# A change to a kernel

A Trainium2 kernel in raw Bass. Each change is traced through the code before it is run; then its result is given, and at the end why.

## The inputs

The reference program's inputs, by name, type and shape:

~~~text
x: float32 [8, 256, 512]
ctx_512: float32 [8, 256, 128]
L0_attn_w_in: float32 [2048, 512]
L0_attn_w_out: float32 [512, 1024]
L0_attn_conv_w: float32 [1024, 1, 4]
L0_attn_conv_b: float32 [1024]
L0_attn_D: float32 [1024]
L0_xattn_Wq: float32 [512, 512]
L0_xattn_Wkv_expand: float32 [1024, 128]
L0_xattn_Wout: float32 [512, 512]
L0_ffn_W_router: float32 [512, 8]
L0_ffn_We_gate: float32 [8, 512, 352]
L0_ffn_We_up: float32 [8, 512, 352]
L0_ffn_We_down: float32 [8, 352, 512]
L0_ffn_Ws_gate: float32 [512, 704]
L0_ffn_Ws_up: float32 [512, 704]
L0_ffn_Ws_down: float32 [704, 512]
~~~

## The kernel

This version passes the check below. Parts that the changes do not touch are left out, as marked.

~~~python
from contextlib import ExitStack
import concourse.bass as bass
from concourse import mybir
F32 = mybir.dt.float32
F32R = mybir.dt.float32r
BF16 = mybir.dt.bfloat16
I32 = mybir.dt.int32
U32 = mybir.dt.uint32
ALU = mybir.AluOpType
ACT = mybir.ActivationFunctionType
AX_X = mybir.AxisListType.X
P = 128
B, S, D = 8, 256, 512
T = B * S
GT = 512
GROUPS = T // GT
GB = GT // S
TILES = GT // P
DC = D // P
# ... lines 20 to 40 left out
def moments(dve, x, ln, step, base, var_done):
    for k in range(ln.n + 3):
        moments_step(dve, x, ln, k, step, base, var_done)
def moments_step(dve, x, ln, k, step, base, var_done):
    n, s = ln.n, ln.stats
    if 0 <= k < n:
        dve.bn_stats(s[:, k], x[:, k]).then_inc(step, 1)
    if k == n:
        dve.wait_ge(step, base + n)
        dve.tensor_tensor(ln.sum[:], s[:, :, 1], s[:, :, 4], ALU.add).then_inc(step, 1)
        dve.tensor_tensor(ln.diff[:], s[:, :, 1], s[:, :, 4], ALU.subtract).then_inc(step, 1)
        dve.tensor_tensor(ln.sq[:], s[:, :, 2], s[:, :, 5], ALU.add).then_inc(step, 1)
    if k == n + 1:
        dve.wait_ge(step, base + n + 3)
        dve.tensor_scalar(ln.mean[:], ln.sum[:], 0.5, None, ALU.mult).then_inc(step, 1)
        dve.tensor_scalar(ln.sq_eps[:], ln.sq[:], 1.0 / D, EPS, ALU.mult, ALU.add).then_inc(step, 1)
        dve.scalar_tensor_tensor(ln.diff_sq[:], ln.diff[:], 0.25, ln.diff[:], ALU.mult, ALU.mult).then_inc(step, 1)
    if k == n + 2:
# ... lines 59 to 65 stand in the diff
        def sem(name):
            return ctx.enter_context(nc.semaphore(name))
        w_raw = sb("a_w_raw", [P, 2, 1024])
# ... lines 69 to 71 left out
        wo_hi = sb("a_wo_hi", [P, JC, D], F32R)
        wo_lo = sb("a_wo_lo", [P, JC, D], F32R)
# ... lines 74 to 84 left out
        xt = sb("a_xt", [P, TILES, D])
        ps_proj = ctx.enter_context(nc.psum_tensor("a_ps_proj", [P, 2, 2, GT], F32))
        ps_out = ctx.enter_context(nc.psum_tensor("a_ps_out", [P, TILES, D], F32))
        w_loaded = [sem("a_w_loaded_even"), sem("a_w_loaded_odd")]
        w_hi_done = sem("a_w_hi_done")
        w_lo_done = sem("a_w_lo_done")
        consts_loaded = sem("a_consts_loaded")
        x_loaded = sem("a_x_loaded")
        xt_loaded = sem("a_xt_loaded")
# ... lines 94 to 99 stand in the diff
        tap_step = sem("a_tap_step")
        conv_done = sem("a_conv_done")
# ... lines 102 to 107 left out
        ln_step = sem("a_ln_step")
        ln_const = sem("a_ln_const")
        var_done = sem("a_var_done")
# ... lines 111 to 126 left out
        def _(sp):
            for c in range(DC):
                sp.dma_start(x_raw[:, c], x_t[0][:, c]).then_inc(chunk_loaded[c], 16)
                if c == 0:
                    sp.dma_start(w_raw[:, 0], w_in[0]).then_inc(w_loaded[0], 16)
# ... lines 132 to 134 left out
            for u in range(1, W_UNITS):
# ... lines 136 to 138 left out
                sp.dma_start(w_raw[:, u % 2], src).then_inc(w_loaded[u % 2], 16)
            sp.wait_ge(first_lo_done, DC)
            with sp.Fori(0, GROUPS - 1) as g:
                sp.wait_ge(x1_ready, TILES * g)
                sp.dma_start(xt[:], x_tok[bass.ds(g, 1)].rearrange("o p t d -> p (o t) d")).then_inc(xt_loaded, 16)
                sp.wait_ge(x_lo_done, g)
                sp.dma_start(x_raw[:], x_t[bass.ds(g + 1, 1)].rearrange("o p c t -> p (o c) t")).then_inc(x_loaded, 16)
            sp.wait_ge(x1_ready, TILES * (GROUPS - 1))
            sp.dma_start(xt[:], x_tok[GROUPS - 1]).then_inc(xt_loaded, 16)
            for u in range(W_UNITS, ALL_UNITS):
                sp.wait_ge(w_lo_done, u - 1)
                sp.dma_start(w_raw[:, u % 2], following[u - W_UNITS][0]).then_inc(w_loaded[u % 2], 16)
            sp.wait_ge(x1_stored, 16)
            sp.dma_start(xt_next[:], x1_dram[0]).then_inc(xt_loaded, 16)
            sp.dma_start(ctx_next[:], ctx_t[0]).then_inc(xt_loaded, 16)
            sp.wait_ge(xt_loaded, 16 * (GROUPS + 2))
        @block.gpsimd
        def _(pool):
# ... lines 157 to 159 left out
            def root(g):
                pool.wait_ge(ln_const, 1)
                pool.wait_ge(var_done, g + 1)
                pool.tensor_tensor(ln.rstd[:], ln.var[:], ln.power[:], ALU.pow).then_inc(rstd_done, 1)
            pool.memset(ln.power[:], -0.5).then_inc(ln_const, 1)
            def split_w(u):
                pool.wait_ge(w_hi_done, u + 1)
# ... lines 167 to 170 left out
            pool.memset(ident[:], 0.0).then_inc(ln_const, 1)
# ... lines 172 to 174 left out
            with pool.Fori(0, GROUPS - 1) as g:
# ... lines 176 to 178 left out
                pool.dma_start(x1_dram[bass.ds(g, 1)].rearrange("o p t d -> p (o t) d"), x1[:]).then_inc(x1_stored, 16)
            for u in range(W_UNITS, ALL_UNITS):
                split_w(u)
            pool.wait_ge(x1_stored, 16 * (GROUPS - 1))
# ... lines 183 to 275 left out
        def _(pe):
            pe.wait_ge(first_lo_done, DC)
            with pe.Fori(0, GROUPS) as g:
                pe.wait_ge(x_lo_done, g)
                for j in range(JC):
                    pe.wait_ge(w_lo_done, j + 1)
                    for side, free in ((0, conv_done), (1, gate_free)):
                        pe.wait_ge(free, JC * g + j + 1)
                        for c in range(DC):
                            mm = three_pass(pe, ps_proj[:, j % 2, side], wi_hi[:, j, c, side], wi_lo[:, j, c, side],
# ... lines 286 to 289 left out
                for j in range(JC):
                    pe.wait_ge(h_lo_done, JC * g + j + 1)
                    for t in range(TILES):
                        mm = three_pass(pe, ps_out[:, t], h_hi[:, j, t * P:(t + 1) * P], h_lo[:, j, t * P:(t + 1) * P],
# ... lines 294 to 312 left out
def cross_attention(nc, x1_dram, ctx_t, weights, x2_dram, left_ln, ident, xt, c_raw, res, ln):
    with ExitStack() as ctx:
        def sb(name, shape, dt=F32):
            return ctx.enter_context(nc.sbuf_tensor("b_" + name, shape, dt))
        def sem(name):
            return ctx.enter_context(nc.semaphore("b_" + name))
# ... lines 319 to 337 left out
        ps_pj = ctx.enter_context(nc.psum_tensor("b_ps_pj", [P, 2, 512], F32))
        ps_s = ctx.enter_context(nc.psum_tensor("b_ps_s", [P, 2, 512], F32))
        ps_t = ctx.enter_context(nc.psum_tensor("b_ps_t", [P, 2, 512], F32))
        ps_o = ctx.enter_context(nc.psum_tensor("b_ps_o", [P, 2, 512], F32))
        consts = sem("consts")
        zeros = sem("zeros")
        xt_loaded = sem("xt_loaded")
# ... lines 345 to 348 left out
        x_ready = sem("x_ready")
# ... lines 350 to 374 left out
        ln_step = sem("ln_step")
        var_done = sem("var_done")
# ... lines 377 to 379 left out
        CONSTS = 6
# ... lines 381 to 391 left out
        def _(sp):
# ... lines 393 to 395 left out
            def load(dram, g, into, done):
                sp.dma_start(into, dram[g] if isinstance(g, int) else dram[bass.ds(g, 1)].rearrange("o p t d -> p (o t) d"))\
                    .then_inc(done, 16)
            def load_next(g):
                sp.wait_ge(x_ready, DC * g + DC)
                load(x1_dram, g + 1, xt[:], xt_loaded)
                sp.wait_ge(c_lo_done, g + 1)
                src = ctx_t[g + 1] if isinstance(g, int) else ctx_t[bass.ds(g + 1, 1)].rearrange("o p t -> p (o t)")
                sp.dma_start(c_raw[:], src).then_inc(c_loaded, 16)
            def store(g):
                sp.wait_ge(x2_ready, TILES * g + TILES)
                dst = x2_dram[g] if isinstance(g, int) else x2_dram[bass.ds(g, 1)].rearrange("o p t d -> p (o t) d")
                sp.dma_start(dst, res[:]).then_inc(x2_stored, 16)
            load_next(0)
            load(x1_dram, 0, res[:], res_loaded)
            with sp.Fori(1, LAST) as g:
                load_next(g)
                store(g - 1)
                sp.wait_ge(x2_stored, 16 * g)
                load(x1_dram, g, res[:], res_loaded)
# ... lines 416 to 421 stand in the diff
            pool.memset(ln.power[:], -0.5).then_inc(consts, 1)
            pool.wait_ge(consts, 2)
            for c in (0, 2):
                pool.affine_select(out=mask[:, c * P:(c + 1) * P], in_=mask[:, c * P:(c + 1) * P], compare_op=ALU.is_ge,
                                   fill=MASKED, base=0, pattern=[[-1, P]], channel_multiplier=1).then_inc(consts, 1)
            pool.memset(k[:], 0.0).then_inc(consts, 1)
            pool.memset(v[:, 2:TILES], 0.0).then_inc(consts, 1)
# ... lines 429 to 431 left out
            def attend(g, root, more):
                for n in range(GH):
# ... lines 434 to 438 left out
                    if root and n == ROOT:
                        pool.wait_ge(var_done, g)
                        pool.tensor_tensor(ln.rstd[:], ln.var[:], ln.power[:], ALU.pow).then_inc(rstd_done, 1)
# ... lines 442 to 451 left out
        def _(act):
            act.preload_act_table_set("exp_and_others")
            def context(g):
                act.wait_ge(c_loaded, 16 * g)
                act.wait_ge(v_ready, DC * g)
                act.activation(c_hi[:], c_raw[:], ACT.Copy).then_inc(c_hi_done, 1)
            def turned(g, c):
                act.wait_ge(x_ready, DC * g + c + 1)
                act.activation(x_hi[:, c], ps_pj[:, c % 2], ACT.Copy).then_inc(x_hi_done, 1)
# ... lines 461 to 488 left out
            act.wait_ge(consts, CONSTS - 1)
# ... lines 490 to 574 left out
        def _(pe):
            pe.sem_inc(pv_done, BANKS)
            def turn(g, c):
                if c == 0:
                    pe.wait_ge(xt_loaded, 16 * g)
                if c >= BANKS:
                    pe.wait_ge(x_lo_done, DC * g + c - BANKS + 1)
                elif not (isinstance(g, int) and g == 0):
                    pe.wait_ge(out_added, DC * (g - 1) + c + BANKS + 1)
                for t in range(TILES):
                    mm = pe.transpose(ps_pj[:, c % 2, t * P:(t + 1) * P], xt[:, t, c * P:(c + 1) * P], ident[:])
                mm.then_inc(x_ready, 1)
            def query(g, c):
# ... lines 588 to 590 left out
                for j in range(DC):
                    mm = three_pass(pe, ps_pj[:, c % 2], wq_hi[:, j, c * P:(c + 1) * P], wq_lo[:, j, c * P:(c + 1) * P],
# ... lines 593 to 609 left out
            def group(g, more):
# ... lines 611 to 613 left out
                for n in range(STEPS):
                    if n < GH:
                        b, c, h = seq(n)
                        pe.wait_ge(max_done, GH * g + n + 1)
                        for u in range(2):
                            qs = slice(b * S + u * P, b * S + (u + 1) * P)
                            ks = slice(b * S, b * S + (u + 1) * P)
                            mm = pe.matmul(ps_s[:, n % 2, u * P:(1 + 2 * u) * P], q[:, c, qs], k[:, c, h, ks],
# ... lines 622 to 624 left out
                    if 0 <= m < GH:
                        pe.wait_ge(norm_done, GH * g + m + 1)
                        pe.wait_ge(pt_free, GH * g + m + 1)
                        for u in range(3):
                            mm = pe.transpose(ps_t[:, m % 2, u * P:(u + 1) * P], pr[:, m % 4, u * P:(u + 1) * P], ident[:])
                        mm.then_inc(pt_ready, 1)
                    m = n - AHEAD - 1
                    if 0 <= m < GH:
# ... lines 633 to 637 left out
                        for u, out, keys in ((0, o[:, 0:S], slice(0, S)), (1, o[:, P:S], slice(S, 3 * P))):
                            mm = pe.matmul(out, v[:, b * GB + u, c, h], pt[:, m % 2, keys],
# ... lines 640 to 650 left out
                for t in range(TILES):
# ... lines 652 to 655 left out
                    for c in range(DC):
                        mm = three_pass(pe, ps_pj[:, t % 2], a_hi[:, c, t * P:(t + 1) * P], a_lo[:, c, t * P:(t + 1) * P],
# ... lines 658 to 672 left out
E_N = 8
DE = 352
DS = 704
E_UNITS = (P, P, DE - 2 * P)
# ... lines 677 to 679 left out
SLOTS = 512
E_TILES = (2 * T + E_N * (SLOTS - 1)) // SLOTS
BLOCKS = SLOTS // P
NB = E_TILES * BLOCKS
NT = T // P
# ... lines 685 to 691 left out
S_PARTS = DC + 4
class Shared:
    def __init__(self, sb, sem):
        U = S_UNITS
# ... lines 696 to 699 left out
        self.x_ready = sem("s_x_ready")
        self.x_hi_done = sem("s_x_hi_done")
        self.x_lo_done = sem("s_x_lo_done")
        self.h_ready = sem("s_h_ready")
# ... lines 704 to 719 left out
    def block(self, sb, psum):
        U = S_UNITS
# ... lines 722 to 729 left out
        self.ps_out = psum("s_ps_out", [P, 2, D], F32)
    BANKS = 2
    U = S_UNITS
    def begin(self, dve):
        dve.sem_inc(self.x_lo_done, self.BANKS)
        dve.sem_inc(self.out_free, self.BANKS)
    def turn(self, pe, xt, ident, n, c):
        pe.wait_ge(self.x_lo_done, DC * n + c + 1)
        for t in range(TILES):
            mm = pe.transpose(self.ps_x[:, c % 2, t * P:(t + 1) * P], xt[:, t, c * P:(c + 1) * P], ident[:])
        mm.then_inc(self.x_ready, 1)
    def x_round(self, act, n, c):
        act.wait_ge(self.x_ready, DC * n + c + 1)
        act.activation(self.x_hi[:, c], self.ps_x[:, c % 2], ACT.Copy).then_inc(self.x_hi_done, 1)
    def x_rest(self, dve, n, c):
# ... lines 745 to 763 stand in the diff
        act.activation(self.sg[rows, u % 2], self.ps_h[0:rows.stop - rows.start, u % 2, 0], ACT.Silu)\
            .then_inc(self.silu_done, 1)
# ... lines 766 to 768 left out
        act.activation(self.h_hi[rows, u], self.hf[rows, u % 2], ACT.Copy).then_inc(self.h_hi_done, 1)
    def up(self, dve, n, u):
        rows = S_ROWS[u]
        dve.wait_ge(self.silu_done, self.U * n + u + 1)
        dve.wait_ge(self.h_lo_done, self.U * n + max(0, u - 1))
        dve.tensor_tensor(self.hf[rows, u % 2], self.ps_h[rows, u % 2, 0 if u == self.U - 1 else 1], self.sg[rows, u % 2],
                          ALU.mult).then_inc(self.h_done, 1)
        dve.wait_ge(self.h_hi_done, self.U * n + u + 1)
        dve.tensor_tensor(self.h_lo[rows, u], self.hf[rows, u % 2], self.h_hi[rows, u].bitcast(F32), ALU.subtract)\
            .then_inc(self.h_lo_done, 1)
    def down(self, pe, n, t):
        pe.wait_ge(self.out_free, TILES * n + t + 1)
        for u, rows in enumerate(S_ROWS):
            pe.wait_ge(self.h_lo_done, self.U * n + u + 1)
            mm = three_pass(pe, self.ps_out[:, t % 2], self.h_hi[rows, u, t * P:(t + 1) * P],
                            self.h_lo[rows, u, t * P:(t + 1) * P], self.dn_hi[rows, u], self.dn_lo[rows, u],
                            u == 0, u == self.U - 1)
        mm.then_inc(self.out_done, 1)
    def add(self, dve, res, n, t):
# ... lines 788 to 800 stand in the diff
        w_hi = sb("w_hi", [P, DC, P], F32R)
        w_lo = sb("w_lo", [P, DC, P], F32R)
        lg_t = sb("lg_t", [E_N, T])
        int_a = sb("int_a", [P, P], I32)
        rank8 = sb("rank8", [P, NT, E_N])
# ... lines 806 to 808 left out
        tile_no = sb("tile_no", [P, E_TILES, E_N])
        keep = sb("keep", [P, E_N, NT])
        unit = sb("unit", [P, E_N])
        lg = sb("lg", [P, NT, E_N])
        pr = sb("pr", [P, NT, E_N])
# ... lines 814 to 841 left out
        consts = sem("consts")
        iotas = sem("iotas")
        loaded = [sem("loaded_even"), sem("loaded_odd")]
        w_loaded = sem("w_loaded")
        w_hi_done = sem("w_hi_done")
# ... lines 847 to 849 left out
        part_lo_done = sem("part_lo_done")
        ln_step = sem("ln_step")
        var_done = sem("var_done")
# ... lines 853 to 855 left out
        padded = sem("padded")
# ... lines 857 to 866 left out
        counted = sem("counted")
        hot_done = sem("hot_done")
# ... lines 869 to 881 stand in the diff
                _, _, rows, cols, src = parts[k]
                dst = w_part[rows, k % 2, 0:cols]
# ... lines 884 to 893 stand in the diff
            sp.wait_ge(x2_ready, TILES)
            sp.dma_start(x2_dram[LAST], kept[:]).then_inc(x2_stored, 16)
            for g in range(2, GROUPS):
                sp.wait_ge(shared.x_ready, DC * (g - 1))
# ... lines 898 to 905 stand in the diff
            sp.wait_ge(expert_known, 1)
            e = sp.value_load(rt.expert_of[0:1, 0:1], min_val=0, max_val=E_N - 1)
            load_expert(sp, e, we_gate_up, we_down, raw, expert_loaded, expert_loaded)
            sp.wait_ge(expert_loaded, 48)
        @block.gpsimd
        def _(pool):
            pool.memset(before[:], 1.0).then_inc(consts, 1)
            pool.memset(ones[:], 1.0).then_inc(consts, 1)
            pool.memset(w_hi[:].bitcast(F32), 0.0).then_inc(consts, 1)
            pool.memset(w_lo[:].bitcast(F32), 0.0).then_inc(consts, 1)
            pool.memset(keep[:], 1.0).then_inc(consts, 1)
            pool.memset(unit[:], 1.0).then_inc(consts, 1)
            pool.wait_ge(var_done, 1)
            pool.tensor_tensor(ln.rstd[:], ln.var[:], ln.power[:], ALU.pow).then_inc(rstd_done, 1)
            pool.wait_ge(consts, 6)
            pool.affine_select(out=before[:], in_=before[:], compare_op=ALU.is_gt, fill=0.0, base=0,
                               pattern=[[1, P]], channel_multiplier=-1).then_inc(consts, 1)
            pool.memset(keep[:, :, 0:1], 0.0).then_inc(consts, 1)
# ... lines 924 to 941 left out
            for k, (hi, lo, rows, cols, _) in enumerate(parts):
                pool.wait_ge(part_hi_done, k + 1)
                if rows.start:
                    pool.wait_ge(part_lo_done, k)
                pool.tensor_tensor(lo, w_part[rows, k % 2, 0:cols], hi.bitcast(F32), ALU.subtract).then_inc(part_lo_done, 1)
            pool.wait_ge(token_known, 1)
            for b in range(BLOCKS):
                pool.indirect_dma_start(xg[:, b], None, x2_rows,
                                        bass.IndirectOffsetOnAxis(ap=rt.token_of[:, b:b + 1], axis=0)).then_inc(x_gathered, 16)
            pool.wait_ge(x_gathered, 16 * BLOCKS)
# ... lines 952 to 960 stand in the diff
                act.activation(hi, w_part[rows, k % 2, 0:cols], ACT.Copy).then_inc(part_hi_done, 1)
            for g in range(GROUPS):
                for c in range(DC):
# ... lines 964 to 969 stand in the diff
                    if (g, c) in PARTS_AT:
                        split_part(PARTS_AT[g, c])
            act.wait_ge(lg_chunk, DC * GROUPS)
            act.activation(lg_t[:, LAST * GT:T], ps_l[0:E_N, LAST % 2], ACT.Copy).then_inc(lg_read, 1)
            act.wait_ge(sub_done, 1)
            act.activation(pr[:], lg[:], ACT.Exp).then_inc(exp_done, 1)
            for u in range(Shared.U):
                shared.gate(act, 0, u)
                if DC + u < S_PARTS:
                    split_part(DC + u)
        @block.vector
        def _(dve):
            steps = [0]
            def link(ins):
# ... lines 984 to 1000 stand in the diff
                return row.rearrange("p (t o) -> p t o", o=1).broadcast_to([P, NT, E_N])
            dve.wait_ge(iotas, 10)
            dve.wait_ge(turned, 1)
            logits = ps_logits.rearrange("p (t e) -> p t e", e=E_N)
# ... lines 1005 to 1010 left out
            shared.up(dve, 0, 0)
            for k in range(2):
                w = rt.weight[:, k]
                link(dve.tensor_reduce(w, pr[:], AX_X, ALU.max))
                link(dve.tensor_tensor(cand[:], pr[:], each(w), ALU.is_equal))
                link(dve.tensor_tensor(cand[:], cand[:], rank8[:], ALU.mult))
                link(dve.tensor_reduce(best[:], cand[:], AX_X, ALU.max))
# ... lines 1018 to 1025 stand in the diff
            total = ps_total.rearrange("p (t e) -> p e t", e=E_N)
            link(dve.tensor_copy(tot[:], total))
            link(dve.tensor_tensor_scan(run[:].rearrange("p e t -> p (e t)"), keep[:].rearrange("p e t -> p (e t)"),
                                        tot[:].rearrange("p e t -> p (e t)"), 0.0, ALU.mult, ALU.add))
            link(dve.tensor_scalar(tiles_i[:], run[:, :, NT - 1], float(SLOTS - 1), None, ALU.add))
# ... lines 1031 to 1037 stand in the diff
                                   ends[:].rearrange("p (o e) -> p o e", o=1).broadcast_to([P, E_TILES, E_N]), ALU.is_ge))
            link(dve.tensor_reduce(ex_f[:], cmp[:], AX_X, ALU.add))
            dve.tensor_scalar(rt.expert_of[:], ex_f[:], float(E_N - 1), None, ALU.min).then_inc(expert_known, 1)
            link(dve.tensor_tensor(tot[:], run[:], tot[:], ALU.subtract))
            link(dve.tensor_tensor(tot[:], tot[:], base[:].rearrange("p (e o) -> p e o", o=1).broadcast_to([P, E_N, NT]),
                                   ALU.add))
            link(dve.tensor_tensor(pos[:], prior, tot[:].rearrange("p e t -> p t e"), ALU.add))
# ... lines 1045 to 1051 stand in the diff
            link(dve.tensor_copy(part_f[:], part_i[:]))
            def spread(x, n):
                return x.rearrange("p k t -> p (k t)").rearrange("p (a o) -> p a o", o=1).broadcast_to([P, 2 * NT, n])
# ... lines 1055 to 1060 stand in the diff
                rows = hot_hi[:, k * NT:(k + 1) * NT]
                ins = dve.tensor_tensor(rows, rows, token[:].rearrange("p (t o) -> p t o", o=1).broadcast_to([P, NT, NB]),
                                        ALU.mult).then_inc(hot_done, 1)
            dve.wait_ge(x2_stored, 16)
            for t in range(TILES - 1):
                shared.add(dve, kept, 0, t)
            dve.wait_ge(placed, 1)
            dve.tensor_copy(rt.token_of[:], ps_token).then_inc(token_known, 1)
            shared.add(dve, kept, 0, TILES - 1)
        @block.tensor
# ... lines 1071 to 1081 stand in the diff
                g, c = n // DC, n % DC
                if n + 2 < DC * GROUPS:
                    turn(n + 2)
                pe.wait_ge(shared.x_lo_done, Shared.BANKS + n + 1)
                if n == 0:
                    pe.wait_ge(w_lo_done, 1)
                if c == 0 and g >= 2:
# ... lines 1089 to 1105 stand in the diff
                    pe.matmul(ps_prior, before[:], rows, start=True, stop=True)
                    pe.matmul(ps_total, ones[:], rows, start=True, stop=True).then_inc(counted, 1)
            pe.wait_ge(part_lo_done, S_PARTS)
            for t in range(TILES):
                if t == TILES - 1:
                    pe.wait_ge(hot_done, 2)
                    for n in range(2 * NT):
                        mm = pe.matmul(ps_token, hot_lo[:, n], hot_hi[:, n], start=n == 0, stop=n == 2 * NT - 1)
                    mm.then_inc(placed, 1)
                shared.down(pe, 0, t)
def load_expert(sp, e, w_gate_up, w_down, raw, gu_loaded, dn_loaded):
    sp.dma_start(raw[0], w_gate_up[bass.ds(e, 1)].rearrange("o p c n -> p (o c) n")).then_inc(gu_loaded, 16)
    load_down(sp, e, w_down, raw, dn_loaded)
def load_down(sp, e, w_down, raw, dn_loaded):
# ... lines 1120 to 1126 stand in the diff
        def sem(name):
            return ctx.enter_context(nc.semaphore("e_" + name))
        U = len(E_UNITS)
        gu_raw, dn_raw = raw
        gu_hi = sb("gu_hi", [P, DC, 2 * DE], F32R)
        gu_lo = sb("gu_lo", [P, DC, 2 * DE], F32R)
        dn_hi = sb("dn_hi", [P, U, D], F32R)
        dn_lo = sb("dn_lo", [P, U, D], F32R)
        index = sb("index", [P, BLOCKS], I32)
        carrier = sb("carrier", [P, 1])
        x_hi = sb("x_hi", [P, DC, SLOTS], F32R)
        x_lo = sb("x_lo", [P, DC, SLOTS], F32R)
        sg = sb("sg", [P, 2, SLOTS])
# ... lines 1140 to 1146 stand in the diff
        gu_loaded = sem("gu_loaded")
        dn_loaded = sem("dn_loaded")
# ... lines 1149 to 1156 left out
        x_ready = sem("x_ready")
        x_hi_done = sem("x_hi_done")
        x_lo_done = sem("x_lo_done")
        h_ready = sem("h_ready")
        silu_done = sem("silu_done")
        h_done = sem("h_done")
        h_hi_done = sem("h_hi_done")
# ... lines 1164 to 1170 stand in the diff
        block = ctx.enter_context(nc.Block())
        @block.sync
        def _(sp):
            def load(i):
                e = sp.value_load(rt.expert_of[0:1, bass.ds(i, 1)], min_val=0, max_val=E_N - 1)
                sp.wait_ge(gu_lo_done, DC * i)
                sp.dma_start(gu_raw, w_gate_up[bass.ds(e, 1)].rearrange("o p c n -> p (o c) n")).then_inc(gu_loaded, 16)
                sp.wait_ge(dn_lo_done, i)
                load_down(sp, e, w_down, raw, dn_loaded)
            sp.dma_start(x2_next, x2_first).then_inc(x2_loaded, 16)
            with sp.Fori(0, LAST) as i:
                load(i + 1)
                sp.wait_ge(y_read, BANKS + BLOCKS * i + BLOCKS)
# ... lines 1184 to 1190 stand in the diff
            pool.memset(carrier[:], 0.0).then_inc(carried, 1)
            def gather(i):
                pool.wait_ge(x_ready, DC * i)
                pool.wait_ge(carried, i)
                pool.tensor_copy(index[:], rt.token_of[:, bass.ds(BLOCKS * i, BLOCKS)]).then_inc(indexed, 1)
                pool.wait_ge(indexed, i)
                pool.tensor_tensor(carrier[:], carrier[:], carrier[:], ALU.add).then_inc(carried, 1)
                for b in range(BLOCKS):
                    pool.indirect_dma_start(xg[:, b], None, x2_rows,
# ... lines 1200 to 1203 left out
            with pool.Fori(0, LAST) as i:
# ... lines 1205 to 1208 left out
        def _(act):
            act.preload_act_table_set("silu_and_others")
            def split_x(i, c):
                act.wait_ge(x_ready, DC * i + c + 1)
                act.activation(x_hi[:, c], ps_x[:, c % 2], ACT.Copy).then_inc(x_hi_done, 1)
            def split_gate_up(i, c):
                if c == 0:
                    act.wait_ge(gu_loaded, 16 * i)
                    act.wait_ge(h_ready, U * i)
                act.activation(gu_hi[:, c], gu_raw[:, c], ACT.Copy).then_inc(gu_hi_done, 1)
# ... lines 1219 to 1227 left out
            def split_down(i):
                act.wait_ge(dn_loaded, 32 * i)
                act.wait_ge(y_ready, BLOCKS * i)
                act.activation(dn_hi[:], dn_raw, ACT.Copy).then_inc(dn_hi_done, 1)
            def hidden(i):
                for u, n in enumerate(E_UNITS):
                    act.wait_ge(h_ready, U * i + u + 1)
                    act.activation(sg[0:n, u % 2], ps_h[0:n, u % 2, 0], ACT.Silu).then_inc(silu_done, 1)
                    if u == 0:
                        split_down(i)
                    act.wait_ge(h_done, U * i + u + 1)
                    act.activation(h_hi[0:n, u], hf[0:n, u % 2], ACT.Copy).then_inc(h_hi_done, 1)
# ... lines 1240 to 1245 left out
        def _(dve):
# ... lines 1247 to 1256 left out
            def hidden(i):
                for u, n in enumerate(E_UNITS):
                    dve.wait_ge(silu_done, U * i + u + 1)
                    dve.wait_ge(h_lo_done, U * i + max(0, u - 1))
                    dve.tensor_tensor(hf[0:n, u % 2], ps_h[0:n, u % 2, 1], sg[0:n, u % 2], ALU.mult).then_inc(h_done, 1)
                    dve.wait_ge(h_hi_done, U * i + u + 1)
                    dve.tensor_tensor(h_lo[0:n, u], hf[0:n, u % 2], h_hi[0:n, u].bitcast(F32), ALU.subtract)\
                        .then_inc(h_lo_done, 1)
            def output(i, b):
                dve.wait_ge(y_ready, BLOCKS * i + b + 1)
                if b == 0:
                    dve.wait_ge(y_stored, 16 * i)
# ... lines 1269 to 1291 left out
        def _(pe):
            def turn(i, c):
                if c == 0:
                    pe.wait_ge(x_gathered, 16 * BLOCKS * i)
                pe.wait_ge(x_lo_done, DC * i + c + 1)
                for b in range(BLOCKS):
                    mm = pe.transpose(ps_x[:, c % 2, b * P:(b + 1) * P], xg[:, b, c * P:(c + 1) * P], ident[:])
                mm.then_inc(x_ready, 1)
            def hidden(i, u):
                n = E_UNITS[u]
                pe.wait_ge(h_done, U * i + max(0, u - 1))
                for s in range(2):
                    at = slice(s * DE + u * P, s * DE + u * P + n)
                    for c in range(DC):
                        if u == 0 and s == 0:
                            pe.wait_ge(x_lo_done, BANKS + DC * i + c + 1)
                            pe.wait_ge(gu_lo_done, DC * i + c + 1)
                        mm = three_pass(pe, ps_h[0:n, u % 2, s], gu_hi[:, c, at], gu_lo[:, c, at], x_hi[:, c], x_lo[:, c],
                                        c == 0, c == DC - 1)
                mm.then_inc(h_ready, 1)
            def down(i, b, units):
                for u in units:
# ... lines 1314 to 1318 left out
                    if u == 0:
                        pe.wait_ge(y_read, BLOCKS * i + b + 1)
                    mm = three_pass(pe, ps_y[:, b % 2], h_hi[0:n, u, b * P:(b + 1) * P], h_lo[0:n, u, b * P:(b + 1) * P],
                                    dn_hi[0:n, u], dn_lo[0:n, u], u == 0, u == U - 1)
                    if u == U - 1:
                        mm.then_inc(y_ready, 1)
            def tile(i, more):
                hidden(i, 0)
                hidden(i, 1)
                if more:
                    turn(i + 1, 0)
                    turn(i + 1, 1)
                hidden(i, 2)
# ... lines 1332 to 1335 left out
                if more:
                    turn(i + 1, 2)
                down(i, 2, range(U))
                if more:
                    turn(i + 1, 3)
                down(i, 3, range(U))
            for c in range(DC):
                turn(0, c)
# ... lines 1344 to 1350 stand in the diff
        def sem(name):
            return ctx.enter_context(nc.semaphore("c_" + name))
        res = sb("res", [P, TILES, D])
        y = sb("y", [P, 2, TILES, D])
        y_kept = sb("y_kept", [P, 2, TILES, D])
        index = sb("index", [P, 2, TILES], I32)
        carrier = sb("carrier", [P, 1])
        ln = Moments(sb, "ln", TILES)
        ln_kept = Moments(sb, "kept", TILES)
        shared.block(sb, lambda name, shape, dt: ctx.enter_context(nc.psum_tensor("c_" + name, shape, dt)))
        ln_const = sem("ln_const")
        xt_loaded = sem("xt_loaded")
# ... lines 1363 to 1370 left out
        ln_step = sem("ln_step")
        var_done = sem("var_done")
# ... lines 1373 to 1386 left out
        def _(sp):
            def tiles(dram, g):
                return dram[g] if isinstance(g, int) else dram[bass.ds(g, 1)].rearrange("o p t d -> p (o t) d")
            with sp.Fori(0, LAST) as g:
                sp.wait_ge(out_stored, 16 * g)
                sp.dma_start(res[:], tiles(x2_tiles, g)).then_inc(res_loaded, 16)
                sp.wait_ge(shared.x_ready, DC * (TURNED + g) + DC)
                sp.dma_start(xt[:], tiles(x2_tiles, g + 1)).then_inc(xt_loaded, 16)
                sp.wait_ge(out_ready, TILES * g + TILES)
                sp.dma_start(tiles(out_tiles, g), res[:]).then_inc(out_stored, 16)
            sp.wait_ge(out_stored, 16 * LAST)
            sp.dma_start(res[:], x2_tiles[LAST]).then_inc(res_loaded, 16)
            sp.wait_ge(kept_ready, TILES)
            sp.dma_start(out_tiles[KEPT], kept[:]).then_inc(kept_stored, 16)
            for t in range(TILES):
                sp.wait_ge(out_ready, TILES * LAST + t + 1)
                sp.dma_start(out_tiles[LAST][:, t], res[:, t]).then_inc(out_stored, 16)
# ... lines 1404 to 1406 left out
        def _(pool):
            def gather(n, into, done):
                if isinstance(n, int):
                    first = (KEPT if n == 0 else 0) * TILES
                    slots = rt.slot[:, :, first:first + TILES]
                else:
                    slots = rt.slot[:, :, bass.ds(TILES * (n - 1), TILES)]
# ... lines 1414 to 1418 left out
                for t in range(TILES):
                    for k in range(2):
                        pool.indirect_dma_start(into[:, k, t], None, y_dram,
                                                bass.IndirectOffsetOnAxis(ap=index[:, k, t:t + 1], axis=0)).then_inc(done, 16)
            pool.memset(ln.power[:], -0.5).then_inc(ln_const, 1)
# ... lines 1424 to 1429 stand in the diff
                pool.wait_ge(var_done, g + 1)
                pool.tensor_tensor(ln.rstd[:], ln.var[:], ln.power[:], ALU.pow).then_inc(rstd_done, 1)
            gather(1, y, y_gathered)
            with pool.Fori(0, LAST) as g:
# ... lines 1434 to 1518 left out
        def _(pe):
            def turn(n, c):
                if c == 0:
                    pe.wait_ge(xt_loaded, 16 * n)
                shared.turn(pe, xt, ident, TURNED + n, c)
            def hidden(n):
                for u in range(Shared.U):
                    shared.hidden(pe, DONE + n, u, x_done=TURNED + n if u == 0 else None)
# ... lines 1527 to 1538 left out
            hidden(LAST)
            for t in range(TILES):
                shared.down(pe, DONE + LAST, t)
def program(nc, x_t, x_tok, w_in, w_out, conv_w, conv_b, gain, ctx_t, w_q, w_kv, w_o, w_router, we_gate_up, we_down,
            ws_gate_up, ws_down, out):
    x1 = nc.dram_tensor("x1", (GROUPS, P, TILES, D), F32, kind="Internal").ap()
    x2 = nc.dram_tensor("x2", (T, D), F32, kind="Internal").ap()
    y = nc.dram_tensor("y_slots", (E_TILES * SLOTS, D), F32, kind="Internal").ap()
    x2_tiles = x2.rearrange("(g t p) d -> g p t d", p=P, t=TILES)
    out_tiles = out.rearrange("(g b) (s p) d -> g p (b s) d", b=GB, p=P)
    with ExitStack() as ctx:
        def sb(name, shape, dt=F32):
            return ctx.enter_context(nc.sbuf_tensor("f_" + name, shape, dt))
        ident = sb("ident", [P, P])
# ... lines 1553 to 1576 stand in the diff
        return np.asarray(inputs["L0_" + name])
    def square(name):
        return get(name).T.reshape(2, 2, P, D).transpose(0, 2, 1, 3).reshape(2, P, 2 * D)
    def gate_up(gate, up, width):
        both = np.stack([get(gate), get(up)], axis=-2)
# ... lines 1582 to 1584 left out
    def shared_gate_up():
        gate, up = get("ffn_Ws_gate"), get("ffn_Ws_up")
        both = np.concatenate([gate, up[:, DS - HALF:], up[:, :DS - HALF]], axis=1)
        return both.reshape(DC, P, 2 * DS).transpose(1, 0, 2)
    x = np.asarray(inputs["x"])
    ctx = np.asarray(inputs["ctx_512"])
# ... lines 1591 to 1621 left out
~~~

## The check

Each version is built for the chip and then run in the instruction-level simulator with its race detector on. The run must end, and the outputs must be finite and agree with the reference within bounds. A version can fail by a data race, a semaphore race, a deadlock, NaN or inf, wrong values, a read of memory that it has not written, or a refusal by the build. The simulator fills memory that was never written with NaN and refuses most reads of bytes that still belong to an earlier tile. The race detector takes semaphore waits and drains, with what follows from them, as order. Queue order serves between TensorE's matmuls and transposes, except in the row-tile case below; on another engine it does not order a compute instruction's write after an earlier compute instruction's read, whatever the distance. It also counts as data races, when nothing orders them, two engines on one PSUM bank and 32-partition quadrant, reads included; two matmuls from different row tiles of one tiling mode into one bank and quadrant; and two Pool instructions in which different Q7 cores both read or both write the same 16 partitions, the cores being counted from each operand's start partition. A wait on an engine's compute instruction covers its earlier compute instructions. Most reads of SBUF or PSUM bytes last written under another tensor's name are refused, padding included.

## Change 1, to the kernel above

~~~diff
--- before.py
+++ after.py
@@ -59,7 +59,7 @@
         dve.wait_ge(step, base + n + 6)
         dve.tensor_tensor(ln.var[:], ln.sq_eps[:], ln.diff_sq[:], ALU.add).then_inc(var_done, 1)
 def gated_conv(nc, x_t, x_tok, w_in, w_out, conv_w, conv_b, gain, x1_dram, arena, following, x1, ln, ident,
-               chunk_loaded, xt_next, ctx_t, ctx_next):
+               xt_next, ctx_t, ctx_next):
     with ExitStack() as ctx:
         def sb(name, shape, dt=F32):
             return ctx.enter_context(nc.sbuf_tensor(name, shape, dt))
@@ -94,6 +94,7 @@
         x_hi_done = sem("a_x_hi_done")
         x_lo_done = sem("a_x_lo_done")
         first_lo_done = sem("a_first_lo_done")
+        chunk_loaded = [sem("a_chunk_loaded_%d" % c) for c in range(DC)]
         proj_done = sem("a_proj_done")
         gate_free = sem("a_gate_free")
         tap_last = sem("a_tap_last")
@@ -416,6 +417,9 @@
             store(LAST - 1)
             sp.wait_ge(x2_stored, 16 * LAST)
             load(x1_dram, LAST, res[:], res_loaded)
+            sp.wait_ge(x_ready, DC * GROUPS)
+            load(x2_dram, 0, xt[:], xt_loaded)
+            sp.wait_ge(xt_loaded, 16 * GROUPS)
         @block.gpsimd
         def _(pool):
             pool.memset(mask[:], 0.0).then_inc(consts, 1)
@@ -745,19 +749,18 @@
         dve.wait_ge(self.x_hi_done, DC * n + c + 1)
         dve.tensor_tensor(self.x_lo[:, c], self.ps_x[:, c % 2], self.x_hi[:, c].bitcast(F32), ALU.subtract)\
             .then_inc(self.x_lo_done, 1)
-    def hidden(self, pe, n, u, x_done=None, sides=(0, 1)):
+    def hidden(self, pe, n, u, x_done=None):
         pe.wait_ge(self.h_done, self.U * n + max(0, u - 1))
         for s, column in ((0, u * P), (1, DS + HALF + u * P)):
-            if s not in sides or (s == 1 and u == self.U - 1):
-                continue
+            if s == 1 and u == self.U - 1:
+                break
             at = slice(column, column + P)
             for c in range(DC):
                 if x_done is not None and s == 0:
                     pe.wait_ge(self.x_lo_done, self.BANKS + DC * x_done + c + 1)
                 mm = three_pass(pe, self.ps_h[:, u % 2, s], self.gu_hi[:, c, at], self.gu_lo[:, c, at],
                                 self.x_hi[:, c], self.x_lo[:, c], c == 0, c == DC - 1)
-        if 1 in sides:
-            mm.then_inc(self.h_ready, 1)
+        mm.then_inc(self.h_ready, 1)
     def gate(self, act, n, u):
         rows = S_ROWS[u]
         act.wait_ge(self.h_ready, self.U * n + u + 1)
@@ -788,13 +791,13 @@
         dve.wait_ge(self.out_done, TILES * n + t + 1)
         dve.tensor_tensor(res[:, t], self.ps_out[:, t % 2], res[:, t], ALU.add).then_inc(self.out_free, 1)
 def route(nc, x2_dram, w_router, sums, ln, ident, shared, w_gate_up, w_down, we_gate_up, we_down, raw, xg, x2_rows,
-          kept, chunk_loaded, rt):
+          kept, x_next, rt):
     with ExitStack() as ctx:
         def sb(name, shape, dt=F32):
             return ctx.enter_context(nc.sbuf_tensor("r_" + name, shape, dt))
         def sem(name):
             return ctx.enter_context(nc.semaphore("r_" + name))
-        xt = sb("xt", [P, 2, TILES, D])
+        xt = (x_next, sb("xt", [P, TILES, D]))
         before = sb("before", [P, P])
         ones = sb("ones", [P, P])
         w_raw = sb("w_raw", [P, DC, E_N])
@@ -869,13 +872,13 @@
         placed = sem("placed")
         step = sem("step")
         CONSTS = 8
-        PARTS_AT = {(1, 1): 0, (1, 3): 1, (2, 3): 2, (3, 2): 3}
+        PARTS_AT = {(1, 1): 0, (1, 3): 1, (3, 0): 2, (3, 2): 3}
         LAST = GROUPS - 1
         block = ctx.enter_context(nc.Block())
         @block.sync
         def _(sp):
             def load(g):
-                sp.dma_start(xt[:, g % 2], x2_dram[g]).then_inc(loaded[g % 2], 16)
+                sp.dma_start(xt[g % 2][:], x2_dram[g]).then_inc(loaded[g % 2], 16)
             def load_part(k):
                 if k >= 2:
                     sp.wait_ge(part_lo_done, k - 1)
@@ -884,10 +887,7 @@
                 if cols == 2 * D:
                     dst = dst.rearrange("p (u n) -> p u n", u=2)
                 sp.dma_start(dst, src).then_inc(part_loaded[k % 2], 16)
-            for c in range(DC):
-                sp.dma_start(xt[:, 0, :, c * P:(c + 1) * P], x2_dram[0][:, :, c * P:(c + 1) * P]).then_inc(chunk_loaded[c], 16)
-                if c == 0:
-                    sp.dma_start(w_raw[:], w_router).then_inc(w_loaded, 16)
+            sp.dma_start(w_raw[:], w_router).then_inc(w_loaded, 16)
             load(1)
             load_part(0)
             load_part(1)
@@ -898,8 +898,7 @@
                 if g == LAST:
                     sp.wait_ge(x2_stored, 16)
                 load(g)
-                load_part(g)
-            for k in range(GROUPS, S_PARTS):
+            for k in range(2, S_PARTS):
                 load_part(k)
             sp.wait_ge(part_lo_done, S_PARTS)
             sp.wait_ge(padded, 1)
@@ -952,9 +951,6 @@
         @block.scalar
         def _(act):
             act.preload_act_table_set("exp_and_others")
-            act.wait_ge(w_loaded, 16)
-            act.wait_ge(consts, CONSTS)
-            act.activation(w_hi[:, :, 0:E_N], w_raw[:], ACT.Copy).then_inc(w_hi_done, 1)
             def split_part(k):
                 hi, _, rows, cols, _ = parts[k]
                 act.wait_ge(part_loaded[k % 2], 16 * (k // 2) + 16)
@@ -964,6 +960,10 @@
                     if g:
                         act.wait_ge(lg_chunk, DC * (g - 1) + c + 1)
                     shared.x_round(act, g, c)
+                    if g == 0 and c == 2:
+                        act.wait_ge(w_loaded, 16)
+                        act.wait_ge(consts, CONSTS)
+                        act.activation(w_hi[:, :, 0:E_N], w_raw[:], ACT.Copy).then_inc(w_hi_done, 1)
                     if g and c == 1:
                         act.wait_ge(lg_chunk, DC * g)
                         act.activation(lg_t[:, (g - 1) * GT:g * GT], ps_l[0:E_N, (g - 1) % 2], ACT.Copy).then_inc(lg_read, 1)
@@ -984,17 +984,22 @@
                 steps[0] += 1
                 ins.then_inc(step, 1)
                 dve.wait_ge(step, steps[0])
-            dve.memset(raw[1][E_UNITS[2]:P, 2], 0.0).then_inc(padded, 1)
-            moments(dve, sums, ln, ln_step, 0, var_done)
+            shared.begin(dve)
+            for k in range(TILES):
+                moments_step(dve, sums, ln, k, ln_step, 0, var_done)
+            for k in range(TILES, TILES + 3):
+                moments_step(dve, sums, ln, k, ln_step, 0, var_done)
+                shared.x_rest(dve, 0, k - TILES)
             dve.wait_ge(rstd_done, 1)
             for t in range(TILES):
                 dve.tensor_scalar(kept[:, t], sums[:, t], ln.mean[:, t:t + 1], ln.rstd[:, t:t + 1],
                                   ALU.subtract, ALU.mult).then_inc(x2_ready, 1)
-            shared.begin(dve)
+            shared.x_rest(dve, 0, DC - 1)
             dve.wait_ge(w_hi_done, 1)
             dve.tensor_tensor(w_lo[:, :, 0:E_N], w_raw[:], w_hi[:, :, 0:E_N].bitcast(F32), ALU.subtract)\
                 .then_inc(w_lo_done, 1)
-            with dve.Fori(0, GROUPS) as g:
+            dve.memset(raw[1][E_UNITS[2]:P, 2], 0.0).then_inc(padded, 1)
+            with dve.Fori(1, GROUPS) as g:
                 for c in range(DC):
                     shared.x_rest(dve, g, c)
             def each(row):
@@ -1018,8 +1023,8 @@
                 link(dve.tensor_tensor(pick[:, k], cand[:], each(best[:]), ALU.is_equal))
                 if k == 0:
                     link(dve.scalar_tensor_tensor(pr[:], pick[:, 0], -4.0, pr[:], ALU.mult, ALU.add))
-                    shared.up(dve, 0, 1)
             dve.tensor_tensor(both[:], pick[:, 0], pick[:, 1], ALU.add).then_inc(both_done, 1)
+            shared.up(dve, 0, 1)
             shared.up(dve, 0, 2)
             dve.wait_ge(counted, 1)
             prior = ps_prior.rearrange("p (t e) -> p t e", e=E_N)
@@ -1031,7 +1036,6 @@
             link(dve.tensor_scalar(tiles_i[:], tiles_i[:], SLOTS.bit_length() - 1, None, ALU.logical_shift_right))
             link(dve.tensor_copy(tiles_f[:], tiles_i[:]))
             link(dve.tensor_tensor_scan(ends[:], unit[:], tiles_f[:], 0.0, ALU.mult, ALU.add))
-            shared.up(dve, 0, 3)
             link(dve.tensor_tensor(base[:], ends[:], tiles_f[:], ALU.subtract))
             link(dve.tensor_scalar(base[:], base[:], float(SLOTS), None, ALU.mult))
             link(dve.tensor_tensor(cmp[:], tile_no[:],
@@ -1045,7 +1049,7 @@
             for k in range(2):
                 link(dve.tensor_tensor(cand[:], pos[:], pick[:, k], ALU.mult))
                 link(dve.tensor_reduce(slot_f[:, k], cand[:], AX_X, ALU.add))
-            shared.up(dve, 0, 4)
+            shared.up(dve, 0, 3)
             link(dve.tensor_copy(rt.slot[:], slot_f[:]))
             link(dve.tensor_scalar(part_i[:, 0], rt.slot[:], P.bit_length() - 1, None, ALU.logical_shift_right))
             link(dve.tensor_scalar(part_i[:, 1], rt.slot[:], P - 1, None, ALU.bitwise_and))
@@ -1055,6 +1059,7 @@
             def repeat(x, n):
                 return x.rearrange("p (o n) -> p o n", o=1).broadcast_to([P, 2 * NT, n])
             link(dve.tensor_tensor(hot_lo[:], repeat(col128[:], P), spread(part_f[:, 1], P), ALU.is_equal))
+            shared.up(dve, 0, 4)
             shared.up(dve, 0, 5)
             link(dve.tensor_tensor(hot_hi[:], repeat(col_nb[:], NB), spread(part_f[:, 0], NB), ALU.is_equal))
             for k in range(2):
@@ -1071,11 +1076,9 @@
         def _(pe):
             def turn(n):
                 g, c = n // DC, n % DC
-                if g == 0:
-                    pe.wait_ge(chunk_loaded[c], 32)
-                elif c == 0:
+                if g and c == 0:
                     pe.wait_ge(loaded[g % 2], 16 * ((g + 1) // 2))
-                shared.turn(pe, xt[:, g % 2], ident, g, c)
+                shared.turn(pe, xt[g % 2], ident, g, c)
             turn(0)
             turn(1)
             for n in range(DC * GROUPS):
@@ -1089,17 +1092,14 @@
                     pe.wait_ge(lg_read, g - 1)
                 three_pass(pe, ps_l[:, g % 2], w_hi[:, c], w_lo[:, c], shared.x_hi[:, c], shared.x_lo[:, c],
                            c == 0, c == DC - 1).then_inc(lg_chunk, 1)
-            pe.wait_ge(part_lo_done, DC)
-            shared.hidden(pe, 0, 0, sides=(0,))
             pe.wait_ge(lg_read, GROUPS)
             for t in range(NT):
                 mm = pe.transpose(ps_logits[:, t * E_N:(t + 1) * E_N], lg_t[:, t * P:(t + 1) * P], ident[0:E_N, 0:E_N])
             mm.then_inc(turned, 1)
-            shared.hidden(pe, 0, 0, sides=(1,))
+            pe.wait_ge(part_lo_done, DC)
             for u in range(Shared.U):
-                if u:
-                    shared.hidden(pe, 0, u)
-                if u == 3:
+                shared.hidden(pe, 0, u)
+                if u == 2:
                     pe.wait_ge(both_done, 1)
                     rows = both[:].rearrange("p t e -> p (t e)")
                     pe.wait_ge(consts, CONSTS)
@@ -1120,7 +1120,7 @@
     rows = w_down[bass.ds(e, 1)].rearrange("o h n -> (o h) n")
     sp.dma_start(raw[1][:, 0:2], rows[0:2 * P].rearrange("(u p) n -> p u n", p=P)).then_inc(dn_loaded, 16)
     sp.dma_start(raw[1][0:E_UNITS[2], 2], rows[2 * P:DE]).then_inc(dn_loaded, 16)
-def experts(nc, x2_rows, w_gate_up, w_down, y_dram, ident, raw, xg, x2_first, x2_next, rt):
+def experts(nc, x2_rows, w_gate_up, w_down, y_dram, ident, raw, xg, x2_first, x2_next, y, y_stored, rt):
     with ExitStack() as ctx:
         def sb(name, shape, dt=F32):
             return ctx.enter_context(nc.sbuf_tensor("e_" + name, shape, dt))
@@ -1140,7 +1140,6 @@
         hf = sb("hf", [P, 2, SLOTS])
         h_hi = sb("h_hi", [P, U, SLOTS], F32R)
         h_lo = sb("h_lo", [P, U, SLOTS], F32R)
-        y = sb("y", [P, BLOCKS, D])
         ps_h = ctx.enter_context(nc.psum_tensor("e_ps_h", [P, 2, 2, SLOTS], F32))
         ps_x = ctx.enter_context(nc.psum_tensor("e_ps_x", [P, 2, 512], F32))
         ps_y = ctx.enter_context(nc.psum_tensor("e_ps_y", [P, 2, D], F32))
@@ -1164,7 +1163,6 @@
         h_lo_done = sem("h_lo_done")
         y_ready = sem("y_ready")
         y_read = sem("y_read")
-        y_stored = sem("y_stored")
         BANKS = 2
         LAST = E_TILES - 1
         y_tiles = y_dram.rearrange("(i b p) d -> i p b d", b=BLOCKS, p=P)
@@ -1184,7 +1182,6 @@
                 sp.dma_start(y_tiles[bass.ds(i, 1)].rearrange("o p b d -> p (o b) d"), y[:]).then_inc(y_stored, 16)
             sp.wait_ge(y_read, BANKS + BLOCKS * E_TILES)
             sp.dma_start(y_tiles[LAST], y[:]).then_inc(y_stored, 16)
-            sp.wait_ge(y_stored, 16 * E_TILES)
             sp.wait_ge(x2_loaded, 16)
         @block.gpsimd
         def _(pool):
@@ -1344,7 +1341,7 @@
             with pe.Fori(0, LAST) as i:
                 tile(i, True)
             tile(LAST, False)
-def combine(nc, x2_tiles, y_dram, out_tiles, ident, shared, kept, xt, rt):
+def combine(nc, x2_tiles, y_dram, out_tiles, ident, shared, kept, xt, y_stored, rt):
     with ExitStack() as ctx:
         def sb(name, shape, dt=F32):
             return ctx.enter_context(nc.sbuf_tensor("c_" + name, shape, dt))
@@ -1424,6 +1421,7 @@
             pool.memset(ln_kept.power[:], -0.5).then_inc(ln_const, 1)
             pool.memset(carrier[:], 0.0).then_inc(carried, 1)
             pool.wait_ge(ln_const, 2)
+            pool.wait_ge(y_stored, 16 * E_TILES)
             gather(0, y_kept, y_kept_gathered)
             pool.wait_ge(y_kept_gathered, 2 * TILES * 16)
             def root(g):
@@ -1553,24 +1551,24 @@
         sums = sb("sums", [P, TILES, D])
         ln = Moments(sb, "attention", TILES)
         conv_ln = Moments(sb, "conv", TILES)
-        chunk_loaded = [ctx.enter_context(nc.semaphore("chunk_loaded_%d" % c)) for c in range(DC)]
+        x_next = sb("x_next", [P, TILES, D])
         with nc.sbuf_tensor("arena", [P, 2 * JC * DC * 2 * P], F32R) as arena, \
-                nc.sbuf_tensor("x1_next", [P, TILES, D], F32) as x1_next, \
                 nc.sbuf_tensor("ctx_next", [P, GT], F32) as ctx_next:
             cross = CrossWeights(arena[:], w_q, w_kv, w_o)
             gated_conv(nc, x_t, x_tok, w_in, w_out, conv_w, conv_b, gain, x1, arena[:], cross.units, sums, conv_ln, ident,
-                       chunk_loaded, x1_next, ctx_t, ctx_next)
-            cross_attention(nc, x1, ctx_t, cross, x2_tiles, conv_ln, ident, x1_next, ctx_next, sums, ln)
+                       x_next, ctx_t, ctx_next)
+            cross_attention(nc, x1, ctx_t, cross, x2_tiles, conv_ln, ident, x_next, ctx_next, sums, ln)
         rt = Routing(sb)
         kept = sums
         shared = Shared(sb, lambda name: ctx.enter_context(nc.semaphore(name)))
         raw = (sb("gate_up_raw", [P, DC, 2 * DE])[:], sb("down_raw", [P, len(E_UNITS), D])[:])
         xg = sb("x_gathered", [P, BLOCKS, D])
         route(nc, x2_tiles, w_router, sums, ln, ident, shared, ws_gate_up, ws_down, we_gate_up, we_down, raw, xg, x2,
-              kept, chunk_loaded, rt)
-        x2_next = sb("x2_next", [P, TILES, D])
-        experts(nc, x2, we_gate_up, we_down, y, ident, raw, xg, x2_tiles[0], x2_next[:], rt)
-        combine(nc, x2_tiles, y, out_tiles, ident, shared, kept, x2_next, rt)
+              kept, x_next, rt)
+        y_tile = sb("y_tile", [P, BLOCKS, D])
+        y_stored = ctx.enter_context(nc.semaphore("y_stored"))
+        experts(nc, x2, we_gate_up, we_down, y, ident, raw, xg, x2_tiles[0], x_next[:], y_tile, y_stored, rt)
+        combine(nc, x2_tiles, y, out_tiles, ident, shared, kept, x_next, y_stored, rt)
 def layouts(inputs):
     import numpy as np
     def get(name):
~~~

### Trace

1. The diff in order.
 - gated_conv: `chunk_loaded` becomes four local semaphores; the parameter goes.
 - cross_attention, SP tail: loads `x2_dram[0]` into `xt` (now `x_next`) on `xt_loaded`.
 - Shared.hidden: `sides` is dropped.
 - route: `xt` becomes `(x_next, r_xt)`; `PARTS_AT` moves; SP no longer loads group 0; parts 2 to 7 load after the groups.
 - route ACT: the `w_hi` rounding moves after `x_round(0, 2)`.
 - route DVE: `begin` goes first, group 0 `x_rest` calls are interleaved with the moments, `w_lo` and `padded` move later, the loop starts at 1, and the `up` calls move.
 - route PE: the chunk waits go; `hidden` is regrouped; counting moves to u == 2.
 - experts and combine: `y` and `y_stored` are passed in from the program; the wait on `y_stored` moves to the combine Pool queue.
 - program: `x_next` and `y_tile` live at the outer level.

2. Local `chunk_loaded`. SP executes `sp.dma_start(x_raw[:, c], x_t[0][:, c]).then_inc(chunk_loaded[c], 16)`, once for each c in 0 to 3. The list is made with `sem(...)` before the block, so the name exists. Route's waits for 32 left with the old list. Closed; the conv readers are in left-out lines.

3. Tail load in cross_attention: can it overwrite `xt` too early, or read `x2` before its store? `sp.wait_ge(x_ready, DC * GROUPS)` is 16, which counts the transposes of all four groups, the last readers of `xt` printed. The preceding `x2_stored` wait of 16 * 3 = 48 covers stores 0, 1 and 2, so `x2_dram[0]` has landed. `xt_loaded` receives 16 for groups 1, 2 and 3, then 16 for this load: 64 = 16 * GROUPS. The full count is what the Trainium skill's DMA page requires for the bytes to be there. The PE's greatest wait is 48, met before `x_ready` can reach 16, so the new increment cannot satisfy it early. This load writes `x_next` under its own name. Closed.

4. Route loads. Group 1 goes to `xt[1]`, `loaded[1]` = 16. Group 2 goes to `xt[0]` after `shared.x_ready` 4, so the four turns of group 0 have read `x_next`; `loaded[0]` = 16, and the PE waits 16 * (3 // 2) = 16. Group 3 goes to `xt[1]` after `x_ready` 8; `loaded[1]` = 32, and the PE waits 16 * 2 = 32. Counts agree.

5. Parts order. ACT takes part 2 at (3, 0) and waits `part_loaded[0]` 32. SP issues `load_part(2)` after `load(3)`, which needs `x_ready` 8 and `x2_stored` 16. Neither needs ACT's (3, 0). `load_part(2)` itself waits `part_lo_done` 1, from part 0 split at (1, 1). No cycle there.

6. Now the start of route, queue by queue, since ACT's `w_hi` and DVE's `w_lo` moved while the PE loop did not.
 - PE: `turn(0)`, `turn(1)`, then for n = 0: `turn(2)`, `pe.wait_ge(shared.x_lo_done, Shared.BANKS + n + 1)` = 3, `if n == 0: pe.wait_ge(w_lo_done, 1)`, then the router matmul. `turn(3)` is issued only at n = 1.
 - ACT: `x_round(0, 0)`, `(0, 1)`, `(0, 2)`, then waits `w_loaded` 16 and `consts` 8, rounds `w_hi`, then `x_round(0, 3)`.
 - DVE: `begin` raises `x_lo_done` to 2; four `bn_stats`; k = 4, 5, 6 each a moments step and `x_rest(0, 0)`, `(0, 1)`, `(0, 2)`; `rstd_done`; four `tensor_scalar`; `x_rest(0, 3)`; then `wait_ge(w_hi_done, 1)` and the `w_lo` subtract.

7. Values for the first trips. `turn(0)` waits `x_lo_done` 1 and `turn(1)` waits 2; both pass on `begin`. `x_ready` becomes 2. ACT rounds chunks 0 and 1, `x_hi_done` = 2. DVE at k = 4 does `x_rest(0, 0)`: `x_lo_done` = 3. That frees `turn(2)` (wait 3) and `x_ready` becomes 3. DVE at k = 5 makes `x_lo_done` 4. ACT rounds chunk 2, `x_hi_done` = 3, and DVE at k = 6 makes `x_lo_done` 5. ACT then rounds `w_hi`, so `w_hi_done` = 1. So far everything advances.

8. Chunk 3: who produces it before `w_lo`? DVE's `shared.x_rest(dve, 0, DC - 1)` executes `dve.wait_ge(self.x_hi_done, DC * n + c + 1)` = 4. The fourth `x_hi_done` comes from `x_round(0, 3)`, which waits `self.x_ready` >= 4. The fourth `x_ready` comes from `turn(3)`. The PE issues `turn(3)` at n = 1, behind the n = 0 wait on `w_lo_done` 1. The only printed increment of `w_lo_done` is the subtract that stands after `x_rest(0, 3)` on DVE. So DVE waits for ACT, ACT for PE, and PE for DVE.

9. Can anything open this ring? `begin` gives credit only to `x_lo_done` and `out_free`, not to `x_ready` or `x_hi_done`. `turn` increments `x_ready` once, on its last transpose, so three turns give exactly 3. The line before the PE loop is `turn(1)`, so no third turn precedes it. Could `w_lo_done` get a second source in left-out lines? The old version placed `w_lo` before any `x_rest`, with a wait of 1 matching its single increment; an earlier source would let the matmul run without `w_lo` ready. In the old order DVE reached `w_lo` without needing chunk 3. Each engine has its own in-order instruction stream, synchronised through semaphores, as the Trainium skill's architecture page states, so DVE cannot reach the subtract past its blocked wait. The ring holds on every schedule.

10. Remaining places, briefly. Regrouped `hidden` gives one `h_ready` per u, as before: the `break` for s == 1 at the last u leaves `mm` set from s == 0. `up(0, 1)` now stands after `both_done`, while PE waits `both_done` after `hidden(0, 2)`, which needs `h_done` 1 from `up(0, 0)`; that does not block. The Pool wait `16 * E_TILES` on `y_stored` precedes the gathers of `y_dram`, and `y_tile` outlives experts. These lie after the stall.

11. Weighing: no fault was found in the phases before route. In route the three-engine ring PE, DVE, ACT closes at chunk 3 of group 0 whatever the timing. The run is forecast to stop there, with PE on `w_lo_done`, DVE on `x_hi_done` 4 and ACT on `x_ready` 4.

Verdict before the run: it deadlocks (chance of passing: 3 in 100).

### Result

The version deadlocked.

~~~text
DeadlockException: Deadlock detected!
simulate(): machine quiescent with 36 timeline(s) still parked — deadlock:
  core 0 I-4410: parked on SemWait { wait: SyncWait { sync_type: semaphore, id: 169, ant_name: Some("s_x_ready"), wait_mode: sem_ge_imm, wait_value: Some(4), wait_reg: None }, receive_overhead_ns: 0 }
  core 0 I-4487: parked on SemWait { wait: SyncWait { sync_type: semaphore, id: 188, ant_name: Some("r_part_hi_done"), wait_mode: sem_ge_imm, wait_value: Some(1), wait_reg: None }, receive_overhead_ns: 35 }
  core 0 I-4530: parked on SemWait { wait: SyncWait { sync_type: semaphore, id: 169, ant_name: Some("s_x_ready"), wait_mode: sem_ge_imm, wait_value: Some(4), wait_reg: None }, receive_overhead_ns: 8 }
  core 0 I-4648: parked on SemWait { wait: SyncWait { sync_type: semaphore, id: 170, ant_name: Some("s_x_hi_done"), wait_mode: sem_ge_imm, wait_value: Some(4), wait_reg: None }, receive_overhead_ns: 7 }
[cut]
~~~

## Trying a fix

Step 8 found this ring. By the code's queue order, ACT is I-4530 (`s_x_ready` 4) and DVE I-4648 (`s_x_hi_done` 4); I-4410 is SP before `load(2)`, I-4487 Pool before part 0. PE's line is cut. The `w_lo` subtract must precede `x_rest(0, 3)`.

~~~diff
--- before.py
+++ after.py
@@ -995,8 +995,8 @@
                 dve.tensor_scalar(kept[:, t], sums[:, t], ln.mean[:, t:t + 1], ln.rstd[:, t:t + 1],
                                   ALU.subtract, ALU.mult).then_inc(x2_ready, 1)
-            shared.x_rest(dve, 0, DC - 1)
             dve.wait_ge(w_hi_done, 1)
             dve.tensor_tensor(w_lo[:, :, 0:E_N], w_raw[:], w_hi[:, :, 0:E_N].bitcast(F32), ALU.subtract)\
                 .then_inc(w_lo_done, 1)
+            shared.x_rest(dve, 0, DC - 1)
             dve.memset(raw[1][E_UNITS[2]:P, 2], 0.0).then_inc(padded, 1)
             with dve.Fori(1, GROUPS) as g:
~~~

`w_hi_done` needs only `x_ready` 3, `w_loaded` and `consts` 8, and Pool's wait on `var_done` is met at k = 6. The subtract then frees PE at n = 0, `turn(3)` gives `x_ready` 4, and ACT and DVE finish chunk 3. No count or space changes. The regrouped `hidden` and `up` calls show no ring in printed lines; the remaining risk is a second fault in PSUM sharing declared in left-out lines. Chance of passing: 88 in 100.

The patched version passed the check.

The pass confirms that the swapped order opens the ring, with no second fault behind it in the simulator; the patched version was not run on a chip. It cures the fault and keeps the rest of the change; chunk 3's rest now queues behind `w_hi_done`. The cause's "must precede" is too strong: a `turn(3)` issued on PE ahead of the `w_lo_done` wait would also break the ring, untested here.

## Why change 1 failed

A wait may stand before an increment on one queue only if what it waits for does not depend on that increment. The rule follows from the code's waits and from the separate instruction stream per engine in the Trainium skill's architecture page. Before the change, DVE made `w_lo` ahead of every `x_rest`, and ACT made `w_hi` ahead of every `x_round`, so neither needed a chunk. A chip would hang too; not run.

The trace in hindsight. The forecast of a deadlock was right. Steps 6 to 8 decided it, and their counts hold: `begin` gives `x_lo_done` 2, three `x_rest` calls bring it to 5, and three turns give `x_ready` 3.

Step 9 leaned on left-out lines when it asked about a second source of `w_lo_done`; the stall is consistent with there being none. Step 2 leaves the convolution's chunk readers unseen. The patched version keeps those lines, the tail load of step 3 and the part order of step 5, and it passes the check, which settles those doubts for the simulator only.

To carry over. When a change moves one engine's production of an operand past a per-chunk step, check whether the consumer waits for that operand before it issues the work that the later chunk's step needs.
